# Reworked start-up of a hand-synchronised attention and MoE block: x loaded in halves, first projection copies moved to ScalarE, first stack fills shared by two DMA issuers

A Trainium2 kernel in raw Bass, reviewed for correctness before it was run.

## The reference

~~~python
import numpy as np
import jax
import jax.numpy as jnp
def _softmax(x, axis=-1):
    return jax.nn.softmax(x, axis=axis)
def _gelu(x):
    return jax.nn.gelu(x, approximate=True)
def _silu(x):
    return jax.nn.silu(x)
def _sigmoid(x):
    return jax.nn.sigmoid(x)
def _layernorm(x, axis=-1, eps=1e-05):
    m = jnp.mean(x, axis=axis, keepdims=True)
    v = jnp.var(x, axis=axis, keepdims=True)
    return (x - m) / jnp.sqrt(v + eps)
def _scatter_add(tgt, idx, src, axis=0):
    return tgt.at[idx].add(src)
def _segment_sum(src, seg, n):
    return jax.ops.segment_sum(src, seg, n)
kernel_name = 'mk_seq_preln_d1_jaxref_r4_d279df'
def setup_inputs(seed: int=0):
    np.random.seed(seed)
    _w = jnp.asarray
    def _L0_attn_setup():
        import jax, jax.numpy as jnp
        import numpy as np
        N_HEADS = 16
        def _rope_tables(C, d_head):
            i = jnp.arange(d_head // 2, dtype=jnp.float32)
            theta = jnp.power(10000.0, -2.0 * (i - 1.0) / d_head)
            ang = jnp.arange(C, dtype=jnp.float32)[:, None] * theta[None, :]
            return (jnp.cos(ang), jnp.sin(ang))
        def _rotate(t, cos, sin):
            te, to = (t[..., 0::2], t[..., 1::2])
            re = te * cos - to * sin
            ro = te * sin + to * cos
            return jnp.stack([re, ro], axis=-1).reshape(t.shape)
        key = jax.random.key(seed)
        k1, k2, k3 = jax.random.split(key, 3)
        B, C, D = (2, 512, 256)
        x = jax.random.normal(k1, (B, C, D), dtype=jnp.float32)
        Wqkv = jax.random.normal(k2, (D, 3 * D), dtype=jnp.float32) * 0.02
        Wout = jax.random.normal(k3, (D, D), dtype=jnp.float32) * 0.02
        bout = jnp.zeros((D,), dtype=jnp.float32)
        return {'x': x, 'Wqkv': Wqkv, 'Wout': Wout, 'bout': bout}
    _L0_attn_in = _L0_attn_setup()
    def _L0_ffn_setup():
        import jax, jax.numpy as jnp
        import numpy as np
        D_MODEL = 256
        EXPERT_DIM = 128
        N_EXPERTS = 8
        TOP_K = 2
        def _sq_relu(h):
            return jnp.square(jax.nn.relu(h))
        key = jax.random.key(seed)
        ks = jax.random.split(key, 6)
        s = 0.02
        x = jax.random.normal(ks[0], (2, 512, D_MODEL), dtype=jnp.float32)
        Ws1 = jax.random.normal(ks[1], (D_MODEL, EXPERT_DIM), dtype=jnp.float32) * s
        Ws2 = jax.random.normal(ks[2], (EXPERT_DIM, D_MODEL), dtype=jnp.float32) * s
        W1 = jax.random.normal(ks[3], (N_EXPERTS, D_MODEL, EXPERT_DIM), dtype=jnp.float32) * s
        W2 = jax.random.normal(ks[4], (N_EXPERTS, EXPERT_DIM, D_MODEL), dtype=jnp.float32) * s
        Wr = jax.random.normal(ks[5], (D_MODEL, N_EXPERTS), dtype=jnp.float32) * s
        return {'x': x, 'Ws1': Ws1, 'Ws2': Ws2, 'W1': W1, 'W2': W2, 'Wr': Wr}
    _L0_ffn_in = _L0_ffn_setup()
    _d = {'L0_attn_x': _L0_attn_in['x'], 'L0_attn_Wqkv': _L0_attn_in['Wqkv'], 'L0_attn_Wout': _L0_attn_in['Wout'], 'L0_attn_bout': _L0_attn_in['bout'], 'L0_ffn_Ws1': _L0_ffn_in['Ws1'], 'L0_ffn_Ws2': _L0_ffn_in['Ws2'], 'L0_ffn_W1': _L0_ffn_in['W1'], 'L0_ffn_W2': _L0_ffn_in['W2'], 'L0_ffn_Wr': _L0_ffn_in['Wr']}
    _x0 = _d['L0_attn_x']
    _d['L0_attn_x'] = jax.random.normal(jax.random.fold_in(jax.random.key(seed), 1), (8, 1024, 256), dtype=_x0.dtype)
    del _x0
    return _d
def reference(L0_attn_x, L0_attn_Wqkv, L0_attn_Wout, L0_attn_bout, L0_ffn_Ws1, L0_ffn_Ws2, L0_ffn_W1, L0_ffn_W2, L0_ffn_Wr):
    def _L0_attn_ref(x, Wqkv, Wout, bout):
        import jax, jax.numpy as jnp
        import numpy as np
        N_HEADS = 16
        def _rope_tables(C, d_head):
            i = jnp.arange(d_head // 2, dtype=jnp.float32)
            theta = jnp.power(10000.0, -2.0 * (i - 1.0) / d_head)
            ang = jnp.arange(C, dtype=jnp.float32)[:, None] * theta[None, :]
            return (jnp.cos(ang), jnp.sin(ang))
        def _rotate(t, cos, sin):
            te, to = (t[..., 0::2], t[..., 1::2])
            re = te * cos - to * sin
            ro = te * sin + to * cos
            return jnp.stack([re, ro], axis=-1).reshape(t.shape)
        B, C, D = x.shape
        H = N_HEADS
        dh = D // H
        qkv = x @ Wqkv
        q, k, v = jnp.split(qkv, 3, axis=-1)
        q = q.reshape(B, C, H, dh).transpose(0, 2, 1, 3)
        k = k.reshape(B, C, H, dh).transpose(0, 2, 1, 3)
        v = v.reshape(B, C, H, dh).transpose(0, 2, 1, 3)
        cos, sin = _rope_tables(C, dh)
        q_rot = _rotate(q, cos, sin)
        k_rot = _rotate(k, cos, sin)
        scale = 1.0 / jnp.sqrt(jnp.asarray(dh, dtype=x.dtype))
        num = jnp.exp(jnp.einsum('bhqd,bhkd->bhqk', q_rot, k_rot) * scale)
        den = jnp.sum(jnp.exp(jnp.einsum('bhqd,bhkd->bhqk', q, k) * scale), axis=-1, keepdims=True)
        attn = num / den
        causal = jnp.tril(jnp.ones((C, C), dtype=bool))
        attn = jnp.where(causal[None, None], attn, 0.0)
        y = jnp.einsum('bhqk,bhkd->bhqd', attn, v)
        y = y.transpose(0, 2, 1, 3).reshape(B, C, D)
        return y @ Wout + bout
    def _L0_ffn_ref(x, Ws1, Ws2, W1, W2, Wr):
        import jax, jax.numpy as jnp
        import numpy as np
        D_MODEL = 256
        EXPERT_DIM = 128
        N_EXPERTS = 8
        TOP_K = 2
        def _sq_relu(h):
            return jnp.square(jax.nn.relu(h))
        shape = x.shape
        xf = x.reshape(-1, D_MODEL)
        out_shared = _sq_relu(xf @ Ws1) @ Ws2
        logits = xf @ Wr
        top_vals, top_idx = jax.lax.top_k(logits, TOP_K)
        rw = jax.nn.softmax(top_vals.astype(jnp.float32), axis=-1).astype(x.dtype)
        onehot = jax.nn.one_hot(top_idx, N_EXPERTS, dtype=x.dtype)
        prob = jnp.einsum('tk,tke->te', rw, onehot)
        prob = jnp.trunc(prob)
        h = _sq_relu(jnp.einsum('td,edf->tef', xf, W1))
        y = jnp.einsum('tef,efd->ted', h, W2)
        out_routed = jnp.einsum('ted,te->td', y, prob)
        return (out_shared + out_routed).reshape(shape)
    x = L0_attn_x
    x = x + _L0_attn_ref(_layernorm(x, axis=-1), L0_attn_Wqkv, L0_attn_Wout, L0_attn_bout)
    x = x + _L0_ffn_ref(_layernorm(x, axis=-1), L0_ffn_Ws1, L0_ffn_Ws2, L0_ffn_W1, L0_ffn_W2, L0_ffn_Wr)
    return x
_drawn_inputs = setup_inputs
def setup_inputs(seed=0):
    import zlib
    import numpy as np
    out = dict(_drawn_inputs(seed))
    spreads = {'L0_attn_bout': (0.0, 0.1)}
    factors = {}
    for name, (base, spread) in spreads.items():
        noise = np.random.default_rng([zlib.crc32(name.encode()), seed]).standard_normal(out[name].shape)
        drawn = base * np.exp(spread * noise) if base else spread * noise
        out[name] = jnp.asarray(drawn.astype(out[name].dtype))
    for name, factor in factors.items():
        out[name] = (out[name] * factor).astype(out[name].dtype)
    return out
~~~

## The kernel before

This version passed the check below.

Parts that the change does not touch are left out, as marked.

~~~python
import concourse.bass as bass
from concourse import mybir
from contextlib import ExitStack
import numpy as np
F32 = mybir.dt.float32
BF16 = mybir.dt.bfloat16
I32 = mybir.dt.int32
ALU = mybir.AluOpType
ACT = mybir.ActivationFunctionType
AXIS_X = mybir.AxisListType.X
B, C, D = 8, 1024, 256
H, DH = 16, 16
HG = 4
G = H // HG
P = 128
NB = C // P
KC = D // P
E, F = 8, 128
HALF = C // 2
PARTS, TERMS = 3, 6
ROWS = TERMS * DH
EPS = 1e-5
SCALE = 1.0 / DH ** 0.5
RING = 3
Q_TERMS = (0, 0, 0, 1, 1, 2)
K_TERMS = (0, 1, 2, 0, 1, 0)
FILLS = 2 * TERMS
CHUNKS = [
# ... lines 29 to 34 left out
DIAGONALS = {2: [(0, 2, 512), (640, 1, 0)], 3: [(0, 2, 512), (768, 1, 0)], 4: [(0, 2, 384)]}
MASKS = {c: len(d) * HG for c, d in DIAGONALS.items()}
MASKS_UNIT = sum(MASKS.values())
# ... lines 38 to 43 left out
STEPS = unit_steps()
NSTEP = len(STEPS)
LAST_STEP = {c: max(s for s, x in enumerate(STEPS) if x[:2] == ("num", c)) for c in range(5)}
FIRST_DEN = next(s for s, x in enumerate(STEPS) if x[0] == "den")
FIRST_NUM = next(s for s, x in enumerate(STEPS) if x[0] == "num")
PIECES = [(0, 0), (0, 1), (1, 0), (1, 1), (2, 0), (2, 1), (2, 2), (3, 1), (3, 0), (3, 2), (4, 0), (4, 1)]
PV_STEPS = [
# ... lines 51 to 55 left out
PV_AT = [dict(zip(steps, PIECES)) for steps in PV_STEPS]
CHUNK_END = [(0, 1), (1, 1), (2, 2), (3, 2), (4, 1)]
Y_FIRST, Y_LAST = [(0, 0), (3, 0)], [(3, 1), (4, 1)]
TAKE_Y = [42, 41, 40, 41]
LOW_LAG = 3
RECIPROCALS = 27
SIDE = [
# ... lines 63 to 73 left out
IN_TWO = {("v", 0), ("v", 1), ("v", 2), ("v", 3), ("qk", 0), ("qk", 2)}
FFN = [("up", 0), ("up", 1), ("down", 0), ("up", 2), ("down", 1), ("up", 3), ("down", 2), ("down", 3)]
PAIR_OF = {1: 1, 2: 0}
LAST_TILES = [("route", 0), ("ffn", 0), ("ffn", 1), ("route", 1), ("ffn", 2), ("ffn", 3), ("route", 2),
              ("ffn", 4), ("ffn", 5), ("ffn", 6), ("ffn", 7)]
TILES = {"v": 4, "xt": 4, "qk": 4 * G, "norm": 4, "acc": 8, "t2": 4, "route": 3, "ffn": 8, "gen": 12 * E}
STATS2 = (1, 44)
STATS1 = {(1, 47): 0, (2, 7): 1, (2, 11): 2, (2, 14): 3, (2, 48): 4}
COPY = (1, 44)
GAP = (2, 36)
BRANCH = (3, 10)
# ... lines 85 to 88 left out
def block(nc, x, w_qkv, w_out, b_out, ws1, ws2, w1, w2, wr, cos_in, sin_in, out):
    x_v = x.rearrange("b (n p) d -> b p n d", p=P)
    out_v = out.rearrange("b (n p) d -> b p n d", p=P)
    scratch = nc.dram_tensor("qk_parts", (2, PARTS, 2, DH * HG, C), BF16, kind="Internal").ap()
    with ExitStack() as ctx:
        def sb(name, shape, dt=F32):
            return ctx.enter_context(nc.sbuf_tensor(name, shape, dt))
        def ps(name, shape):
            return ctx.enter_context(nc.psum_tensor(name, shape, F32))
        def sem(name):
            return ctx.enter_context(nc.semaphore(name))
# ... lines 100 to 142 left out
        routed_i = sb("routed_i", [1, 1], I32)
        gate = sb("gate", [P, 2 * P])
        w1_now = sb("w1_now", [P, KC, F])
        w2_now = sb("w2_now", [P, D])
        scores = ps("scores", [P, RING, 2 * HALF])
        y_ps = ps("y_ps", [P, HALF])
        side = ps("side", [P, HALF])[:, :]
        loaded = sem("loaded")
        tables_loaded = sem("tables_loaded")
        more_loaded = sem("more_loaded")
        consts = sem("consts")
        weights_ready = sem("weights_ready")
        x_loaded = sem("x_loaded")
        plain_sent = sem("plain_sent")
        rot_sent = sem("rot_sent")
        plain_stacked = [sem("plain_stacked0"), sem("plain_stacked1")]
        rot_stacked = [sem("rot_stacked0"), sem("rot_stacked1")]
        out_sent = sem("out_sent")
        scores_ready = sem("scores_ready")
        exp_done = sem("exp_done")
        masked = sem("masked")
        chunk_used = sem("chunk_used")
        y_ready = sem("y_ready")
        y_taken = sem("y_taken")
        spread_ready = sem("spread_ready")
        den_used = sem("den_used")
# ... lines 169 to 173 left out
        middle_ready = sem("middle_ready")
        low_ready = sem("low_ready")
        x_acc_used = sem("x_acc_used")
        x_copied = sem("x_copied")
        gap_ready = sem("gap_ready")
        gap_exped = sem("gap_exped")
        weight_ready = sem("weight_ready")
        hidden_ready = sem("hidden_ready")
        routed_ready = sem("routed_ready")
        expert_loaded = sem("expert_loaded")
        gate_ready = sem("gate_ready")
        out_ready = sem("out_ready")
        program = ctx.enter_context(nc.Block())
        MORE_LOADS = 13
        held = {e: sem(f"held_{e}") for e in ("sp", "pool", "pe", "dve")}
        def at1(b, per, k):
            return b * per + k + 1
        def score_tile(n):
            return scores[:, n % RING, :]
        def bank(n):
            n %= 2 * RING
            return scores[:, n // 2, n % 2 * HALF:(n % 2 + 1) * HALF]
        def at(b, per, k):
            return b * per + k
        stage = probs[:, 0, 0, 0:KC * 2 * D].rearrange("p (k n) -> p k n", k=KC)
        @program.sync
        def _(sp):
            w_qkv_v = w_qkv.rearrange("(k p) n -> p k n", p=P)
            sp.dma_start(x_in[:, :, :], x_v[0]).then_inc(x_loaded, 16)
            sp.dma_start(stage, w_qkv_v[:, :, 0:2 * D]).then_inc(loaded, 16)
            sp.dma_start(cos_sb[:, :], cos_in).then_inc(tables_loaded, 16)
            sp.dma_start(sin_sb[:, :], sin_in).then_inc(tables_loaded, 16)
            sp.dma_start(w_v[:, :, :], w_qkv_v[:, :, 2 * D:3 * D]).then_inc(more_loaded, 16)
            wo_v = w_out.rearrange("(p a j d) n -> a j d p n", p=2, a=2, j=HG)
            for a in range(2):
                for j in range(HG):
                    sp.dma_start(w_o[32 * j + DH * a:32 * j + DH * (a + 1), :, :], wo_v[a, j]).then_inc(more_loaded, 16)
            sp.dma_start(bias[:, :], b_out.rearrange("(a n) -> a n", a=1).to_broadcast([P, D])).then_inc(more_loaded, 16)
            sp.dma_start(ws1_sb[:, :, :], ws1.rearrange("(k p) f -> p k f", p=P)).then_inc(more_loaded, 16)
            sp.dma_start(ws2_sb[:, :], ws2).then_inc(more_loaded, 16)
            sp.dma_start(wr_sb[:, :, 0:E], wr.rearrange("(k p) e -> p k e", p=P)).then_inc(more_loaded, 16)
            def send_parts(b, g):
                parity = g % 2
                for half in range(2):
                    for kind, sent, stacked in ((0, plain_sent, plain_stacked), (1, rot_sent, rot_stacked)):
                        if half == 0 and not (isinstance(b, int) and b == 0 and g == 0):
                            sp.wait_ge(stacked[1 - parity], at(b, 2 * FILLS * 16, (g + parity) // 2 * FILLS * 16))
                            sp.sem_inc(held["sp"], 1)
                        sp.wait_ge(low_ready, at(b, 16, 4 * g + 2 * half + kind + 1))
                        sp.sem_inc(held["sp"], 1)
                        sp.dma_start(scratch[kind, :, :, :, half * HALF:(half + 1) * HALF].rearrange("c s r t -> (s r) c t"),
                                     parts[:, kind, :, :]).then_inc(sent, 16)
                        if half == 1:
                            if kind == 0 and not (isinstance(b, int) and b == 0 and g < 2):
                                sp.wait_ge(scores_ready, at(b, G * NSTEP, (g - 1) * NSTEP))
                                sp.sem_inc(held["sp"], 1)
                            fill_stacks(b, g, kind, sent, stacked)
            def fill_stacks(b, g, kind, sent, stacked):
                parity = g % 2
                sp.wait_ge(sent, at(b, 8 * 16, 2 * 16 * (g + 1)))
                sp.sem_inc(held["sp"], 1)
                src = scratch[kind].rearrange("c s (d h) t -> c s d (h t)", h=HG)
                for a, terms in enumerate((Q_TERMS, K_TERMS)):
                    for term, part in enumerate(terms):
                        sp.dma_start(stack[term:ROWS:TERMS, parity, kind, a, :], src[part, a]).then_inc(stacked[parity], 16)
            def batch(b, first, last):
                for g in range(G):
# ... lines 241 to 243 left out
                        send_parts(b + 1, 0)
                    if g == 1 and not last:
                        sp.wait_ge(x_copied, at(b, 1, 1))
                        sp.sem_inc(held["sp"], 1)
                        sp.dma_start(x_in[:, :, :], x_v[b + 1]).then_inc(x_loaded, 16)
                if not first:
                    for pair in range(G):
                        send_out(b - 1, pair)
            def send_out(b, g):
                sp.wait_ge(out_ready, at(b, G, g + 1))
                sp.sem_inc(held["sp"], 1)
                sp.dma_start(out_v[b][:, 2 * g:2 * g + 2, :], x_mid[:, 2 * g:2 * g + 2, :]).then_inc(out_sent, 16)
            sp.sem_inc(out_sent, 1)
            send_parts(0, 0)
            batch(0, True, False)
            with sp.Fori(1, B - 1) as b:
                batch(b, False, False)
            batch(B - 1, False, True)
            sp.wait_ge(taken["gen"], at1(B - 1, TILES["gen"], TILES["gen"]))
            for g in range(G):
                send_out(B - 1, g)
            sp.wait_ge(out_sent, at1(B, 16 * G, 0))
        @program.gpsimd
        def _(pool):
            nc.gpsimd.memset(ones[:, :], 1.0).then_inc(consts, 1)
            nc.gpsimd.memset(wr_sb[:, :, E:32], 0.0).then_inc(consts, 1)
            nc.gpsimd.memset(ident[:, :], 0.0).then_inc(consts, 1)
            nc.gpsimd.memset(swap[:, :], 0.0).then_inc(consts, 1)
            nc.gpsimd.memset(v_sb[:, :, :, :, :], 0.0).then_inc(consts, 1)
            pool.wait_ge(consts, 5)
            swap_v = swap[:, :].rearrange("p (u w v) -> p w u v", w=2, v=HG)
            for w in range(2):
# ... lines 276 to 280 left out
            def mask(b, g, c):
                for j in range(HG):
                    step = LAST_STEP[c] - (HG - 1 - j if c < 4 else 1 - j // 2)
                    pool.wait_ge(exp_done, at(b, G * NSTEP, g * NSTEP + step + 1))
                    pool.sem_inc(held["pool"], 1)
                    for col, n, stride in DIAGONALS[c]:
# ... lines 287 to 292 left out
                        nc.gpsimd.affine_select(out=v, in_=v, compare_op=ALU.is_ge, fill=0.0, base=0,
                                                pattern=pattern, channel_multiplier=-1).then_inc(masked, 1)
            def low_part(b, g, t):
                if t % 2 == 0:
                    pool.wait_ge(raw_ready, at(b, 8, 2 * g + t // 2 + 1))
                    nc.gpsimd.tensor_tensor(rot[:, :], raw[:, :], cos_sb[:, t // 2 * HALF:(t // 2 + 1) * HALF], ALU.mult)
                pool.wait_ge(middle_ready, at(b, 16, 4 * g + t + 1))
                nc.gpsimd.tensor_tensor(parts[:, t % 2, 2, :], rest[:, :], parts[:, t % 2, 1, :], ALU.subtract
                                        ).then_inc(low_ready, 1)
            def load_experts(b):
                pool.wait_ge(routed_ready, at(b, 1, 1))
                pool.sem_inc(held["pool"], 1)
                count = pool.value_load(routed_i[0:1, 0:1], min_val=0, max_val=C)
                with pool.If(count > 0):
                    with pool.Fori(0, E) as e:
                        pool.wait_ge(taken["gen"], at1(b, TILES["gen"], 0) + e * 12)
                        pool.sem_inc(held["pool"], 1)
                        pool.dma_start(w1_now[:, :, :], w1[bass.ds(e, 1)].rearrange("e (k p) f -> p (e k) f", p=P)
                                       ).then_inc(expert_loaded, 16)
                        pool.dma_start(w2_now[:, :], w2[bass.ds(e, 1)].rearrange("e f d -> f (e d)")
                                       ).then_inc(expert_loaded, 16)
                with pool.Else():
                    pool.sem_inc(expert_loaded, 32 * E)
            def batch(b, first, last):
                for g in range(G):
                    for s in range(NSTEP):
                        if (g, s) == COPY:
                            if not first:
                                pool.wait_ge(x_acc_used, at(b, 1, 0))
                            else:
                                pool.wait_ge(x_loaded, 16)
                            nc.gpsimd.tensor_tensor(x_acc[:, :, :], x_in[:, :, :],
                                                    bias[:, :].unsqueeze(1).to_broadcast([P, NB, D]), ALU.add
                                                    ).then_inc(x_copied, 1)
                        for c in DIAGONALS:
                            if s == LAST_STEP[c] + 1:
                                mask(b, g, c)
                        kind, t = SIDE[g].get(s - LOW_LAG, ("none", 0))
                        if kind == "qk" and runs("qk", g, first, last):
                            b1, g1 = (b, g + 1) if g < G - 1 else (b + 1, 0)
                            low_part(b1, g1, t)
                        if (g, s) == BRANCH and not first:
                            load_experts(b - 1)
            pool.wait_ge(loaded, 16)
            for k in range(KC):
                for g in range(G):
                    for a in range(2):
                        src = stage[:, k, a * D + g * HG * DH:a * D + (g + 1) * HG * DH].rearrange("p (h d) -> p d h", d=DH)
                        dst = w_qk[:, k, g, a * HG * DH:(a + 1) * HG * DH].rearrange("p (d h) -> p d h", h=HG)
                        last = nc.gpsimd.tensor_copy(dst, src)
            last.then_inc(weights_ready, 1)
            pool.wait_ge(tables_loaded, 32)
            for t in range(4):
                low_part(0, 0, t)
            pool.wait_ge(more_loaded, 16 * MORE_LOADS)
            batch(0, True, False)
            with pool.Fori(1, B - 1) as b:
                batch(b, False, False)
            batch(B - 1, False, True)
            load_experts(B - 1)
        @program.scalar
        def _(act):
            def batch(b, first):
                for g in range(G):
                    for s, step in enumerate(STEPS):
                        act_step(b, first, g, s, step)
                        if (g, s) == GAP and not first:
                            exp_gap(b - 1)
            def act_step(b, first, g, s, step):
                n = g * NSTEP + s
                act.wait_ge(scores_ready, at(b, G * NSTEP, n + 1))
                src = score_tile(n)
                if step[0] == "den":
                    _, j, i = step
                    if s == FIRST_DEN and not (first and g < 2):
                        act.wait_ge(den_used, at(b, G, g - 1))
                    nc.scalar.activation(src, src, ACT.Exp, scale=SCALE,
                                         accum_out=den[:, g % 2, i, j:j + 1]).then_inc(exp_done, 1)
# ... lines 371 to 373 left out
                if j == 0 and not (first and chunk < 2):
                    act.wait_ge(chunk_used, at(b, 5 * G, chunk - 1))
                if j == 0 and first and chunk < 2:
                    act.wait_ge(weights_ready, 1)
                if c < 4:
                    nc.scalar.activation(probs[:, chunk % 2, j, :], src, ACT.Exp, scale=SCALE).then_inc(exp_done, 1)
                else:
                    nc.scalar.activation(probs[:, chunk % 2, j:j + 2, 0:HALF], src.rearrange("p (a n) -> p a n", a=2),
                                         ACT.Exp, scale=SCALE).then_inc(exp_done, 1)
            def exp_gap(b):
                act.wait_ge(gap_ready, at(b, 1, 1))
                nc.scalar.activation(gap_exp[:, :], gap[:, :], ACT.Exp).then_inc(gap_exped, 1)
            batch(0, True)
            with act.Fori(1, B) as b:
                batch(b, False)
            exp_gap(B - 1)
        @program.tensor
        def _(pe):
            pe.wait_ge(consts, 8)
            def scores_step(b, first, g, s, step):
                n = g * NSTEP + s
                if n >= RING:
                    pe.wait_ge(exp_done, at(b, G * NSTEP, n - RING + 1))
                elif not first:
                    user = max(m for m in range(G * NSTEP) if m % RING == n)
# ... lines 399 to 439 left out
            def v_tile(b, t, i):
# ... lines 441 to 443 left out
                if i == 1:
                    mm.then_inc(full["v"], 1)
            def xt_tile(b, t, side=side):
                pe.wait_ge(xn_ready, at(b, 4, t + 1))
                for k in range(KC):
                    for i in range(2):
                        mm = nc.tensor.transpose(side[:, (2 * k + i) * P:(2 * k + i + 1) * P], xn[:, t % 2, i, k * P:(k + 1) * P],
                                                 ident[:, :])
                mm.then_inc(full["xt"], 1)
            def qk_tile(b, g, t, k, side=side):
                half = t // 2
                if t % 2 == 0:
                    if t == 0 and k == 0 and g == 0:
                        pe.wait_ge(taken["xt"], at(b, 4, 4))
                    mm = nc.tensor.matmul(side, w_qk[:, k, g, :], xnt[:, k, half * HALF:(half + 1) * HALF],
                                          start=k == 0, stop=k == KC - 1)
                    if k == 0:
                        return
                else:
                    pe.wait_ge(low_ready, at(b, 16, 4 * g + t))
                    for i in range(PARTS):
                        mm = nc.tensor.matmul(side, swap[:, :], parts[:, 0, i, :], start=i == 0, stop=i == PARTS - 1)
                mm.then_inc(full["qk"], 1)
            def norm_tile(b, pair, t, side=side):
                pe.wait_ge(spread_ready, at(b, 4, 2 * pair + t + 1))
                for i in range(NB // 2):
                    mm = nc.tensor.transpose(side[:, i * P:(i + 1) * P], spread[t][:, i * P:(i + 1) * P], ident[:, :])
                mm.then_inc(full["norm"], 1)
            def acc_tile(b, pair, t, side=side):
                if t == 0:
# ... lines 474 to 501 left out
            def ffn_tile(b, t, side=side):
# ... lines 503 to 507 left out
                else:
                    pe.wait_ge(hidden_ready, at(b, 4, pair + 1))
                    for i in range(2):
                        mm = nc.tensor.matmul(side[:, i * D:(i + 1) * D], hidden2[:, pair % 2, i * P:(i + 1) * P], ws2_sb[:, :],
                                              start=True, stop=True)
                mm.then_inc(full["ffn"], 1)
            def experts(b, before=()):
                pe.wait_ge(routed_ready, at(b, 1, 1))
                pe.sem_inc(held["pe"], 1)
                count = pe.value_load(routed_i[0:1, 0:1], min_val=0, max_val=C)
                with pe.If(count > 0):
# ... lines 519 to 521 left out
                    with pe.Fori(0, E) as e:
# ... lines 523 to 525 left out
                        for pair in range(4):
                            pe.wait_ge(gate_ready, at(b, 4 * E, pair + 1) + e * 4)
                            pe.wait_ge(taken["gen"], base + 3 * pair)
                            for i in range(2):
                                mm = nc.tensor.transpose(side[:, i * P:(i + 1) * P], gate[:, i * P:(i + 1) * P], ident[:, :])
                            mm.then_inc(full["gen"], 1)
                            pe.wait_ge(taken["gen"], base + (3 * pair + 1))
                            for k in range(KC):
                                mm = nc.tensor.matmul(side[:, 0:2 * P], w1_now[:, k, :], xn2t[:, k, 2 * pair * P:2 * (pair + 1) * P],
                                                      start=k == 0, stop=k == KC - 1)
                            mm.then_inc(full["gen"], 1)
                            pe.wait_ge(taken["gen"], base + (3 * pair + 2))
                            for i in range(2):
                                mm = nc.tensor.matmul(side[:, i * D:(i + 1) * D], hidden[:, i * P:(i + 1) * P], w2_now[:, :],
                                                      start=True, stop=True)
                            mm.then_inc(full["gen"], 1)
                with pe.Else():
                    pe.sem_inc(full["gen"], TILES["gen"])
# ... lines 544 to 578 left out
            def batch(b, first, last):
                before = [("qk", b, 3)] + ([] if first else [("ffn", b - 2, TILES["ffn"] - 1)])
                for g in range(G):
                    parity = g % 2
                    for s, step in enumerate(STEPS):
                        if s == FIRST_DEN:
                            pe.wait_ge(plain_stacked[parity], at(b, 2 * FILLS * 16, (g // 2 + 1) * FILLS * 16))
                        if s == FIRST_NUM:
                            pe.wait_ge(rot_stacked[parity], at(b, 2 * FILLS * 16, (g // 2 + 1) * FILLS * 16))
                        scores_step(b, first, g, s, step)
                        if s in PV_AT[g]:
                            heads_step(b, first, g, s)
                        before = side_step(b, first, last, g, s, before)
                        if (g, s) == BRANCH and not first:
                            experts(b - 1, before)
                            before = before + [("gen", b - 1, TILES["gen"] - 1)]
            for t in range(4):
                xt_tile(0, t, bank(t))
            pe.wait_ge(weights_ready, 1)
            for t in range(4):
                for k in range(KC if t % 2 == 0 else 1):
                    qk_tile(0, 0, t, k, bank(4 + t))
            pe.wait_ge(more_loaded, 16 * MORE_LOADS)
            batch(0, True, False)
            with pe.Fori(1, B - 1) as b:
                batch(b, False, False)
            batch(B - 1, False, True)
            last = B - 1
            for t in range(2):
                norm_tile(last, 1, t, bank(t))
            for t in range(4):
                acc_tile(last, 1, t, bank(2 + t))
            for t in range(4):
                t2_tile(last, t, bank(t))
            pe.wait_ge(taken["t2"], at(last, 4, 4))
            for n, (kind, t) in enumerate(LAST_TILES):
# ... lines 615 to 621 left out
        def _(dve):
            def settle():
                dve.drain()
            def inverse_root(n, var, result):
# ... lines 626 to 632 left out
                for i in range(3):
# ... lines 634 to 638 left out
                    settle()
            def block_stats(src, t):
                for i in (2 * t, 2 * t + 1):
                    nc.vector.bn_stats(stats[:, i, :], src[:, i, :])
            def layernorm_stats(which):
# ... lines 644 to 647 left out
                inverse_root(NB, mean_var[:, which, :, 1], rstd[:, which, :])
            def layernorm(src, which, t, ready):
                for i in range(2):
                    blk = 2 * t + i
# ... lines 652 to 654 left out
            def v_tile(b, first, t):
                if t == 0 and not first:
                    dve.wait_ge(chunk_used, at(b, 5 * G, 0))
                dve.wait_ge(full["v"], at(b, 4, t + 1))
                for a in range(2):
                    src = side.rearrange("p (i q a c) -> p i q a c", i=2, a=2, c=HG * DH)[:, :, :, a, :]
# ... lines 661 to 664 left out
                last.then_inc(taken["v"], 1)
            def xt_tile(b, t, side=side):
                dve.wait_ge(full["xt"], at(b, 4, t + 1))
                nc.vector.tensor_copy(xnt[:, :, 2 * t * P:(2 * t + 2) * P], side.rearrange("p (k n) -> p k n", k=KC)
                                      ).then_inc(taken["xt"], 1)
                if t < 2:
                    layernorm(x_in, 0, t + 2, xn_ready)
            def split(kind, src):
                nc.vector.tensor_copy(parts[:, kind, 0, :], src)
                settle()
                nc.vector.tensor_tensor(rest[:, :], src, parts[:, kind, 0, :], ALU.subtract)
            def middle(kind):
                settle()
                nc.vector.tensor_copy(parts[:, kind, 1, :], rest[:, :]).then_inc(middle_ready, 1)
            def qk_tile(b, g, t, very_first, side=side):
                half = t // 2
                cols = slice(half * HALF, (half + 1) * HALF)
                dve.wait_ge(full["qk"], at(b, 16, 4 * g + t + 1))
                if not (very_first and half == 0):
                    dve.wait_ge((plain_sent, rot_sent)[t % 2], at(b, 8 * 16, 16 * (2 * g + half)))
                if t % 2 == 0:
                    if not (very_first and t == 0):
                        dve.wait_ge(low_ready, at(b, 16, 4 * g + t))
                    nc.vector.tensor_copy(raw[:, :], side).then_inc(taken["qk"], 1)
                    dve.drain().then_inc(raw_ready, 1)
                    split(0, raw[:, :])
                    middle(0)
                else:
                    dve.wait_ge(low_ready, at(b, 16, 4 * g + t))
                    nc.vector.tensor_tensor(rest[:, :], side, sin_sb[:, cols], ALU.mult).then_inc(taken["qk"], 1)
                    settle()
                    nc.vector.tensor_tensor(rot[:, :], rot[:, :], rest[:, :], ALU.add)
                    settle()
                    split(1, rot[:, :])
                    middle(1)
# ... lines 700 to 703 left out
            def spread_reciprocals(lows):
                dve.wait_ge(low_ready, lows)
                for t in range(2):
                    blocks = slice((1 - t) * NB // 2, (2 - t) * NB // 2)
# ... lines 708 to 712 left out
            def take_y(b, g, t):
# ... lines 714 to 720 left out
                else:
                    nc.vector.tensor_tensor(y, y_ps[:, :], y, ALU.add).then_inc(y_taken, 1)
                settle()
            def norm_tile(b, pair, t, side=side):
                dve.wait_ge(full["norm"], at(b, 4, 2 * pair + t + 1))
                y = y_sb[:, pair, (1 - t) * HALF:(2 - t) * HALF]
                nc.vector.tensor_tensor(y, side, y, ALU.mult).then_inc(taken["norm"], 1)
            def acc_tile(b, pair, t, side=side):
                if pair == 0 and t == 0:
# ... lines 730 to 732 left out
                blocks = slice(2 * t, 2 * t + 2)
                dve.wait_ge(full["acc"], at(b, 8, 4 * pair + t + 1))
                src = side.rearrange("p (i d) -> p i d", i=2)
                into = x_mid if pair else x_acc
                nc.vector.tensor_tensor(into[:, blocks, :], src, x_acc[:, blocks, :], ALU.add).then_inc(taken["acc"], 1)
                if pair:
                    if t == 3:
# ... lines 740 to 743 left out
            def t2_tile(b, t, side=side):
                dve.wait_ge(full["t2"], at(b, 4, t + 1))
                nc.vector.tensor_copy(xn2t[:, :, 2 * t * P:(2 * t + 2) * P], side.rearrange("p (k n) -> p k n", k=KC)
                                      ).then_inc(taken["t2"], 1)
                if t < 2:
                    layernorm(x_mid, 1, t + 2, xn2_ready)
            def route_tile(b, t, side=side):
                dve.wait_ge(full["route"], at(b, TILES["route"], t + 1))
                if t == 0:
                    nc.vector.tensor_copy(logits_t[:, :], side[:, 0:2 * P]).then_inc(taken["route"], 1)
# ... lines 754 to 757 left out
                else:
                    nc.vector.tensor_reduce(routed[:, :], side[0:1, 0:NB], AXIS_X, ALU.add).then_inc(taken["route"], 1)
                    settle()
                    nc.vector.tensor_copy(routed_i[:, :], routed[:, :]).then_inc(routed_ready, 1)
                if t == 1:
# ... lines 763 to 765 left out
                    settle()
                    nc.vector.tensor_tensor(gap[:, :], top[:, :, 1], top[:, :, 0], ALU.subtract).then_inc(gap_ready, 1)
            def route(b):
                dve.wait_ge(gap_exped, at(b, 1, 1))
# ... lines 770 to 774 left out
            def ffn_tile(b, t, side=side):
                what, pair = FFN[t]
                dve.wait_ge(full["ffn"], at(b, TILES["ffn"], t + 1))
                if what == "up":
                    h = hidden2[:, pair % 2, :]
                    nc.vector.tensor_scalar(h, side[:, 0:2 * P], 0.0, None, ALU.max).then_inc(taken["ffn"], 1)
                    settle()
                    nc.vector.tensor_tensor(h, h, h, ALU.mult).then_inc(hidden_ready, 1)
                else:
                    y = x_mid[:, 2 * pair:2 * pair + 2, :]
# ... lines 785 to 787 left out
            def experts(b):
# ... lines 789 to 791 left out
                with dve.If(count > 0):
# ... lines 793 to 796 left out
                    with dve.Fori(0, E) as e:
                        base = at(b, TILES["gen"], 0) + e * 12
                        for pair in range(4):
# ... lines 800 to 803 left out
                            settle()
                            dve.wait_ge(full["gen"], base + (3 * pair + 1))
                            nc.vector.tensor_copy(gate[:, :], side[:, 0:2 * P]).then_inc(taken["gen"], 1)
                            settle()
                            dve.wait_ge(full["gen"], base + (3 * pair + 2))
                            nc.vector.scalar_tensor_tensor(hidden2[:, 0, :], side[:, 0:2 * P], 0.0, gate[:, :], ALU.max, ALU.mult)
                            settle()
                            nc.vector.tensor_tensor(hidden[:, :], hidden2[:, 0, :], hidden2[:, 0, :], ALU.mult
                                                    ).then_inc(taken["gen"], 1)
                            dve.wait_ge(full["gen"], base + (3 * pair + 3))
                            x = x_mid[:, 2 * pair:2 * pair + 2, :]
                            nc.vector.tensor_tensor(x, side.rearrange("p (i d) -> p i d", i=2), x, ALU.add
# ... lines 816 to 821 left out
            def batch(b, first, last):
                for g in range(G):
                    b0, g0 = (b, g - 1) if g else (b - 1, G - 1)
                    for s in range(NSTEP):
# ... lines 826 to 838 left out
                        if (g, s) in STATS1 and not last:
                            t0 = STATS1[g, s]
                            if t0 == 0:
                                dve.wait_ge(x_loaded, at(b, 16, 32))
                            if t0 < 4:
                                block_stats(x_in, t0)
                            else:
                                layernorm_stats(0)
                                for t0 in range(2):
                                    layernorm(x_in, 0, t0, xn_ready)
                        if s == TAKE_Y[g]:
                            take_y(b, g, 0)
                        if kind == "v":
                            v_tile(b, first, t)
                        elif kind == "xt":
                            xt_tile(b + 1, t)
                        elif kind == "qk":
                            b1, g1 = (b, g + 1) if g < G - 1 else (b + 1, 0)
                            qk_tile(b1, g1, t, False)
                        elif kind == "norm":
                            norm_tile(b - PAIR_OF[g], PAIR_OF[g], t)
                        elif kind == "acc":
                            acc_tile(b - PAIR_OF[g], PAIR_OF[g], t)
                        elif kind == "t2":
                            t2_tile(b - 1, t)
                        elif kind == "route":
                            if t == 2:
                                route(b - 1)
                            route_tile(b - 1, t)
                        elif kind == "ffn":
                            ffn_tile(b - 1, t)
                        if (g, s) == BRANCH and not first:
                            experts(b - 1)
                    take_y(b, g, 1)
            dve.sem_inc(taken["ffn"], 1)
            dve.sem_inc(taken["gen"], 1)
            dve.wait_ge(x_loaded, 16)
            for t in range(4):
                block_stats(x_in, t)
            layernorm_stats(0)
            for t in range(2):
                layernorm(x_in, 0, t, xn_ready)
            for t in range(4):
                xt_tile(0, t, bank(t))
            dve.wait_ge(tables_loaded, 32)
            for t in range(4):
                qk_tile(0, 0, t, True, bank(4 + t))
            batch(0, True, False)
            with dve.Fori(1, B - 1) as b:
                batch(b, False, False)
            batch(B - 1, False, True)
            last_b = B - 1
            reciprocals(last_b, G - 1)
            spread_reciprocals(at(last_b, 16, 16))
            for t in range(2):
                norm_tile(last_b, 1, t, bank(t))
            for t in range(4):
                acc_tile(last_b, 1, t, bank(2 + t))
            layernorm_stats(1)
# ... lines 898 to 906 left out
_INS = ['L0_attn_x', 'L0_attn_Wqkv', 'L0_attn_Wout', 'L0_attn_bout', 'L0_ffn_Ws1', 'L0_ffn_Ws2', 'L0_ffn_W1',
# ... lines 908 to 916 left out
def kernel(**inputs):
# ... lines 918 to 923 left out
    for name in _INS:
        a = _np.ascontiguousarray(inputs[name])
        arrays[f"in_{name}"] = a
        args.append(nc.dram_tensor(f"in_{name}", a.shape, _mybir.dt.from_np(a.dtype), kind="ExternalInput").ap())
    for name, a in zip(("cos", "sin"), rope_tables()):
        arrays[f"in_{name}"] = a
        args.append(nc.dram_tensor(f"in_{name}", a.shape, _mybir.dt.from_np(a.dtype), kind="ExternalInput").ap())
    args.append(nc.dram_tensor("out_0", (B, C, D), _mybir.dt.float32, kind="ExternalOutput").ap())
# ... lines 932 to 935 left out
~~~

## The change

The change shortens the serial path before the first score matmul of batch 0. The first x tile arrives as two DMAs so that statistics can start on the first half. ScalarE takes over the first PSUM evacuations. Both column halves of the plain projection are split before either rotated half, with idle `y_sb` serving as the second set of `raw`, `rot` and `rest`. Stores and stack fills for group 0 are divided between the SP and Activation queues, and the counters end the prologue at the values the steady-state batch code expects.

~~~diff
--- before.py
+++ after.py
@@ -151,9 +151,11 @@
         tables_loaded = sem("tables_loaded")
         more_loaded = sem("more_loaded")
         consts = sem("consts")
         weights_ready = sem("weights_ready")
+        x_first = sem("x_first")
         x_loaded = sem("x_loaded")
+        first_sent = [sem("first_sent0"), sem("first_sent1")]
         plain_sent = sem("plain_sent")
         rot_sent = sem("rot_sent")
         plain_stacked = [sem("plain_stacked0"), sem("plain_stacked1")]
         rot_stacked = [sem("rot_stacked0"), sem("rot_stacked1")]
@@ -182,8 +184,11 @@
         routed_ready = sem("routed_ready")
         expert_loaded = sem("expert_loaded")
         gate_ready = sem("gate_ready")
         out_ready = sem("out_ready")
+        raw_of = [raw[:, :], y_sb[:, 0, 0:HALF]]
+        rot_of = [rot[:, :], y_sb[:, 0, HALF:C]]
+        rest_of = [rest[:, :], y_sb[:, 1, 0:HALF]]
         program = ctx.enter_context(nc.Block())
         MORE_LOADS = 13
         held = {e: sem(f"held_{e}") for e in ("sp", "pool", "pe", "dve")}
         def at1(b, per, k):
@@ -198,9 +203,10 @@
         stage = probs[:, 0, 0, 0:KC * 2 * D].rearrange("p (k n) -> p k n", k=KC)
         @program.sync
         def _(sp):
             w_qkv_v = w_qkv.rearrange("(k p) n -> p k n", p=P)
-            sp.dma_start(x_in[:, :, :], x_v[0]).then_inc(x_loaded, 16)
+            sp.dma_start(x_in[:, 0:NB // 2, :], x_v[0][:, 0:NB // 2, :]).then_inc(x_first, 16)
+            sp.dma_start(x_in[:, NB // 2:NB, :], x_v[0][:, NB // 2:NB, :]).then_inc(x_loaded, 16)
             sp.dma_start(stage, w_qkv_v[:, :, 0:2 * D]).then_inc(loaded, 16)
             sp.dma_start(cos_sb[:, :], cos_in).then_inc(tables_loaded, 16)
             sp.dma_start(sin_sb[:, :], sin_in).then_inc(tables_loaded, 16)
             sp.dma_start(w_v[:, :, :], w_qkv_v[:, :, 2 * D:3 * D]).then_inc(more_loaded, 16)
@@ -252,10 +258,24 @@
             def send_out(b, g):
                 sp.wait_ge(out_ready, at(b, G, g + 1))
                 sp.sem_inc(held["sp"], 1)
                 sp.dma_start(out_v[b][:, 2 * g:2 * g + 2, :], x_mid[:, 2 * g:2 * g + 2, :]).then_inc(out_sent, 16)
+            def first_parts(kind, half, sent):
+                sp.dma_start(scratch[kind, :, :, :, half * HALF:(half + 1) * HALF].rearrange("c s r t -> (s r) c t"),
+                             parts[:, half, :, :]).then_inc(sent, 16)
             sp.sem_inc(out_sent, 1)
-            send_parts(0, 0)
+            for half in range(2):
+                sp.wait_ge(low_ready, half + 1)
+                first_parts(0, half, first_sent[half])
+            for half in range(2):
+                sp.wait_ge(first_sent[half], 16)
+            sp.sem_inc(plain_sent, 32)
+            src = scratch[0].rearrange("c s (d h) t -> c s d (h t)", h=HG)
+            for term, part in enumerate(Q_TERMS):
+                sp.dma_start(stack[term:ROWS:TERMS, 0, 0, 0, :], src[part, 0]).then_inc(plain_stacked[0], 16)
+            sp.wait_ge(low_ready, 4)
+            first_parts(1, 1, rot_sent)
+            fill_stacks(0, 0, 1, rot_sent, rot_stacked)
             batch(0, True, False)
             with sp.Fori(1, B - 1) as b:
                 batch(b, False, False)
             batch(B - 1, False, True)
@@ -319,8 +339,9 @@
                         if (g, s) == COPY:
                             if not first:
                                 pool.wait_ge(x_acc_used, at(b, 1, 0))
                             else:
+                                pool.wait_ge(x_first, 16)
                                 pool.wait_ge(x_loaded, 16)
                             nc.gpsimd.tensor_tensor(x_acc[:, :, :], x_in[:, :, :],
                                                     bias[:, :].unsqueeze(1).to_broadcast([P, NB, D]), ALU.add
                                                     ).then_inc(x_copied, 1)
@@ -341,10 +362,16 @@
                         dst = w_qk[:, k, g, a * HG * DH:(a + 1) * HG * DH].rearrange("p (d h) -> p d h", h=HG)
                         last = nc.gpsimd.tensor_copy(dst, src)
             last.then_inc(weights_ready, 1)
             pool.wait_ge(tables_loaded, 32)
-            for t in range(4):
-                low_part(0, 0, t)
+            for n in range(4):
+                half = n % 2
+                if n < 2:
+                    pool.wait_ge(raw_ready, half + 1)
+                    nc.gpsimd.tensor_tensor(rot_of[half], raw_of[half], cos_sb[:, half * HALF:(half + 1) * HALF], ALU.mult)
+                pool.wait_ge(middle_ready, n + 1)
+                nc.gpsimd.tensor_tensor(parts[:, half, 2, :], rest_of[half], parts[:, half, 1, :], ALU.subtract
+                                        ).then_inc(low_ready, 1)
             pool.wait_ge(more_loaded, 16 * MORE_LOADS)
             batch(0, True, False)
             with pool.Fori(1, B - 1) as b:
                 batch(b, False, False)
@@ -382,8 +409,22 @@
                                          ACT.Exp, scale=SCALE).then_inc(exp_done, 1)
             def exp_gap(b):
                 act.wait_ge(gap_ready, at(b, 1, 1))
                 nc.scalar.activation(gap_exp[:, :], gap[:, :], ACT.Exp).then_inc(gap_exped, 1)
+            for t in range(4):
+                act.wait_ge(full["xt"], t + 1)
+                nc.scalar.activation(xnt[:, :, 2 * t * P:(2 * t + 2) * P], bank(t).rearrange("p (k n) -> p k n", k=KC),
+                                     ACT.Copy).then_inc(taken["xt"], 1)
+            for half in range(2):
+                act.wait_ge(full["qk"], half + 1)
+                nc.scalar.activation(raw_of[half], bank(4 + half), ACT.Copy).then_inc(raw_ready, 1)
+            for half in range(2):
+                act.wait_ge(first_sent[half], 16)
+            src = scratch[0].rearrange("c s (d h) t -> c s d (h t)", h=HG)
+            for term, part in enumerate(K_TERMS):
+                act.dma_start(stack[term:ROWS:TERMS, 0, 0, 1, :], src[part, 1]).then_inc(plain_stacked[0], 16)
+            act.wait_ge(low_ready, 3)
+            act.dma_start(scratch[1, :, :, :, 0:HALF].rearrange("c s r t -> (s r) c t"), parts[:, 0, :, :]).then_inc(rot_sent, 16)
             batch(0, True)
             with act.Fori(1, B) as b:
                 batch(b, False)
             exp_gap(B - 1)
@@ -594,12 +635,19 @@
                             before = before + [("gen", b - 1, TILES["gen"] - 1)]
             for t in range(4):
                 xt_tile(0, t, bank(t))
             pe.wait_ge(weights_ready, 1)
-            for t in range(4):
-                for k in range(KC if t % 2 == 0 else 1):
-                    qk_tile(0, 0, t, k, bank(4 + t))
+            for t in (0, 2):
+                for k in range(KC):
+                    qk_tile(0, 0, t, k, bank(4 + t // 2))
+            for half in range(2):
+                pe.wait_ge(low_ready, half + 1)
+                for i in range(PARTS):
+                    mm = nc.tensor.matmul(bank(half), swap[:, :], parts[:, half, i, :], start=i == 0, stop=i == PARTS - 1)
+                mm.then_inc(full["qk"], 1)
             pe.wait_ge(more_loaded, 16 * MORE_LOADS)
+            pe.wait_ge(raw_ready, 2)
+            pe.wait_ge(taken["qk"], 4)
             batch(0, True, False)
             with pe.Fori(1, B - 1) as b:
                 batch(b, False, False)
             batch(B - 1, False, True)
@@ -675,17 +723,15 @@
                 nc.vector.tensor_tensor(rest[:, :], src, parts[:, kind, 0, :], ALU.subtract)
             def middle(kind):
                 settle()
                 nc.vector.tensor_copy(parts[:, kind, 1, :], rest[:, :]).then_inc(middle_ready, 1)
-            def qk_tile(b, g, t, very_first, side=side):
+            def qk_tile(b, g, t):
                 half = t // 2
                 cols = slice(half * HALF, (half + 1) * HALF)
                 dve.wait_ge(full["qk"], at(b, 16, 4 * g + t + 1))
-                if not (very_first and half == 0):
-                    dve.wait_ge((plain_sent, rot_sent)[t % 2], at(b, 8 * 16, 16 * (2 * g + half)))
+                dve.wait_ge((plain_sent, rot_sent)[t % 2], at(b, 8 * 16, 16 * (2 * g + half)))
                 if t % 2 == 0:
-                    if not (very_first and t == 0):
-                        dve.wait_ge(low_ready, at(b, 16, 4 * g + t))
+                    dve.wait_ge(low_ready, at(b, 16, 4 * g + t))
                     nc.vector.tensor_copy(raw[:, :], side).then_inc(taken["qk"], 1)
                     dve.drain().then_inc(raw_ready, 1)
                     split(0, raw[:, :])
                     middle(0)
@@ -853,9 +899,9 @@
                         elif kind == "xt":
                             xt_tile(b + 1, t)
                         elif kind == "qk":
                             b1, g1 = (b, g + 1) if g < G - 1 else (b + 1, 0)
-                            qk_tile(b1, g1, t, False)
+                            qk_tile(b1, g1, t)
                         elif kind == "norm":
                             norm_tile(b - PAIR_OF[g], PAIR_OF[g], t)
                         elif kind == "acc":
                             acc_tile(b - PAIR_OF[g], PAIR_OF[g], t)
@@ -871,19 +917,39 @@
                             experts(b - 1)
                     take_y(b, g, 1)
             dve.sem_inc(taken["ffn"], 1)
             dve.sem_inc(taken["gen"], 1)
-            dve.wait_ge(x_loaded, 16)
+            dve.wait_ge(x_first, 16)
             for t in range(4):
+                if t == 2:
+                    dve.wait_ge(x_loaded, 16)
                 block_stats(x_in, t)
             layernorm_stats(0)
-            for t in range(2):
+            for t in range(4):
+                if t >= 2:
+                    dve.wait_ge(full["xt"], t - 1)
                 layernorm(x_in, 0, t, xn_ready)
-            for t in range(4):
-                xt_tile(0, t, bank(t))
+            def first_split(half, src):
+                nc.vector.tensor_copy(parts[:, half, 0, :], src)
+                settle()
+                nc.vector.tensor_tensor(rest_of[half], src, parts[:, half, 0, :], ALU.subtract)
+                settle()
+                nc.vector.tensor_copy(parts[:, half, 1, :], rest_of[half]).then_inc(middle_ready, 1)
+            for half in range(2):
+                dve.wait_ge(raw_ready, half + 1)
+                first_split(half, raw_of[half])
             dve.wait_ge(tables_loaded, 32)
-            for t in range(4):
-                qk_tile(0, 0, t, True, bank(4 + t))
+            for half in range(2):
+                dve.wait_ge(full["qk"], half + 3)
+                dve.wait_ge(low_ready, half + 1)
+                nc.vector.tensor_tensor(rest_of[half], bank(half), sin_sb[:, half * HALF:(half + 1) * HALF], ALU.mult
+                                        ).then_inc(taken["qk"], 2)
+                settle()
+                nc.vector.tensor_tensor(rot_of[half], rot_of[half], rest_of[half], ALU.add)
+                settle()
+                dve.wait_ge(first_sent[half], 16)
+                first_split(half, rot_of[half])
+            dve.wait_ge(rot_sent, 32)
             batch(0, True, False)
             with dve.Fori(1, B - 1) as b:
                 batch(b, False, False)
             batch(B - 1, False, True)
~~~

## The check

The check is the build for the chip, then a run in the instruction-level simulator with its race detector on. The run must end, and the outputs must be finite and agree with the reference within bounds. The ways it can end:

A. it passes
B. a data race: two accesses to the same memory (SBUF, PSUM or DRAM) that nothing orders, a PSUM bank conflict among them
C. a semaphore race: a wait that different increments can meet, or an increment or clear that is not ordered with a wait and can change what the wait sees
D. deadlock or hang: instructions wait on each other for ever, whether the build finds the cycle, the simulator stops, or the run times out
E. NaN or inf turns up in an output or on the way
F. wrong values: finite, but they differ from the reference by more than the check allows
G. a read of memory that was never written or still holds another tile's data, or an access out of bounds
H. the build refuses the kernel: no space, an operand or instruction that the hardware rules do not allow, or a check of the builder such as low-precision accumulation
I. the chip stops the program with an error

## The review, before the run

Only the prologue and the state it hands to `batch(0, ...)` change, so the review follows each reused buffer and each counter up to that point.

**`parts`, now indexed by half.** This is the riskiest reuse, because the rotated split overwrites the plain parts of the same half.
- The plain readers on other engines are Pool, the PE swap matmul and the SP store.
- Before the rotated `first_split`, DVE waits `full["qk"], half + 3`, `low_ready, half + 1` and `first_sent[half], 16`, which covers all three.
- Pool rewrites `parts[:, half, 2, :]` only after `middle_ready` 3 or 4, which follows those waits.
- The next overwrite is in `qk_tile(0, 1, 0)`. The rotated stores come from ACT (half 0, after `low_ready` 3) and SP (half 1, after `low_ready` 4). `dve.wait_ge(rot_sent, 32)` needs both.

**`y_sb` as scratch.**
- Pool's last read of `rest_of[1]` precedes `low_ready` 4, then SP's store, then `rot_sent` 32, which DVE holds before any `take_y`.
- ACT's write of `raw_of[1]` is ordered by `raw_ready` 2.
- The in-place rotated add has a `settle()` on both sides.

**PSUM.**
- Transposes use banks 0–3, the projections banks 4 and 5, and the swaps banks 0 and 1.
- PE waits `taken["xt"]` 4 inside `qk_tile` before any projection, so ACT has emptied banks 0–3 before the swaps reuse two of them.
- The first three score tiles cover all six banks with no `exp_done` wait. PE holds `taken["xt"]` 4, `raw_ready` 2 (banks 4, 5) and `taken["qk"]` 4 (banks 0, 1) by then. No bank has two engines on it.

**`xn`, `xnt`, `x_in`.**
- `dve.wait_ge(full["xt"], t - 1)` frees slot t % 2 for t = 2 and 3.
- DVE no longer waits `full["xt"]` 4 itself. It waits `raw_ready`, which ACT raises after waiting `full["xt"]` 4 and `full["qk"]`, so later `xn` writes stay ordered.
- The first statistics cover blocks 0–3, exactly the first DMA. `x_loaded` guards t = 2.
- Pool's copy waits both halves. SP reloads `x_in` only after `x_copied`.

**DRAM scratch and stacks.**
- SP and ACT both wait both `first_sent` semaphores before reading `scratch[0]`.
- `fill_stacks` waits `rot_sent` 32 before reading `scratch[1]`.
- Group 1 overwrites the scratch only after `plain_stacked[0]` and `rot_stacked[0]` reach 192.

**Counts.**
- `plain_stacked[0]`: 6 SP plus 6 ACT DMAs × 16 = 192, the value PE waits for.
- `rot_sent`: 16 + 16 = 32, so neither DMA alone meets the wait.
- `plain_sent`: one `sem_inc` of 32 after both stores; group 1 waits 32.
- `raw_ready` 2, `middle_ready` 4, `low_ready` 4, `full["qk"]` 4, `taken["qk"]` 2 + 2 = 4, `taken["xt"]` 4. All match the old totals.
- `x_loaded` is 16 and then 32, matching `at(b, 16, 32)`.
- Where the incrementing engine changes, the hand-over is ordered. DVE has waited `raw_ready` 2 before raising it to 3, and PE has waited `taken["xt"]` 4 before DVE raises it to 5.

**Deadlock.** ACT's copies feed PE's projections and then ACT's raw copies. Those feed DVE's split, Pool, and SP, PE and DVE. ACT's later waits (`first_sent`, `low_ready` 3) depend only on work that needs nothing further from ACT. There is no cycle.

**Numerics and shapes.** A ScalarE Copy computes in fp32, as the Trainium skill's "ScalarE: Activation LUTs" states, so the three-part split sees the same values. The cos, sin and scratch column slices all follow `half`. Shapes match the replaced copies.

**Least trusted.** `.then_inc(taken["qk"], 2)` sits on a DVE instruction, while the skill's overview says compute semaphores step by 1. Standalone `sem_inc` with larger values already exists (`full["gen"]` by 96), so an add of 2 probably encodes, but no visible engine instruction did it before. The new DMAs also follow waits without the `held` increment used elsewhere. Their waits are constants, and nothing visible makes that increment necessary for ordering.

A 77%, B 6%, C 5%, D 2%, E 1%, F 2%, G 1%, H 5%, I 1%

Forecast: A

## The result

The version passed the check. It also gave the right result on a Trainium2 chip.

## Which parts matter

Each of these was run through the same check:

- the change without its part at lines 202 to 257 (from `sp.dma_start(x_in[:, :, :], x_v[0]).then_inc(x_loaded, 16)`) of the kernel before: deadlocked ("DeadlockException: Deadlock detected! / simulate(): machine quiescent with 57 timeline(s) still parked — deadlock: /   core 0 I-1741: parked on SemWait { wait: SyncWait { sync_type: semaphore, id: 125, ant_name: Some("xt_full"), wait_mode: sem_ge_imm, wait_value: Some(1), wait_reg: None }, receive_overhead_ns: 8 }")
- the change without its part at lines 386 to 602 (from `batch(0, True)`) of the kernel before: deadlocked ("DeadlockException: Deadlock detected! / simulate(): machine quiescent with 40 timeline(s) still parked — deadlock: /   core 0 I-1731: parked on SemWait { wait: SyncWait { sync_type: semaphore, id: 116, ant_name: Some("scores_ready"), wait_mode: sem_ge_imm, wait_value: Some(1), wait_reg: None }, receive_overhead_ns: 4 }")

## Why

The prologue holds because each reused buffer has a wait, direct or through a chain, and each counter that the printed later waits use reaches `batch(0, ...)` at the value the older code left.

**`parts`.** Each half is written twice, first plain and then rotated. Three other engines use the plain copy: Pool's subtract, PE's swap matmul and SP's store. Before the second `first_split`, DVE waits `full["qk"], half + 3`, `low_ready, half + 1` and `first_sent[half], 16`, one for each. Without the last wait, DVE could overwrite `parts` while SP's store was still reading it. The later overwrite by group 1 is held by `dve.wait_ge(rot_sent, 32)`, which needs both the ACT store and the SP store.

**PSUM banks 0 and 1.** They hold transposes, then the swap products, then the first score tile. The wait for `taken["xt"]` at 4 inside `qk_tile` comes before any swap. `pe.wait_ge(taken["qk"], 4)` comes before `batch(0, True, False)`. That line holds the opening score steps until DVE's `sin_sb` products have read the banks. The step order is in left-out lines, so whether those steps need that line is not pinned down.

**`y_sb` as scratch.** Pool's last read of `rest_of[1]` precedes the fourth `low_ready`. SP's rotated store follows that, and DVE waits for the store before any `take_y`.

**Split fills.** SP and ACT each issue six plain fills into `plain_stacked[0]`, and 12 × 16 = 192 is PE's wait. Both issuers wait for both `first_sent` semaphores first, so neither reads a half of `scratch[0]` that has not landed. With one shared semaphore, waiting for less than the total could have mixed the two stores.

**Counts.** Two ACT copies raise `raw_ready` to 2. Two projections and two swaps raise `full["qk"]` to 4. Two DVE products with `.then_inc(taken["qk"], 2)` raise `taken["qk"]` to 4. An increment of 1 would have left it at 2 and parked PE at its new wait. That variant was not run.

The two partial runs show that the engines' parts depend on each other.

- **SP part removed.** The old load raises only `x_loaded`, and nothing raises `x_first`. DVE's first data wait, `dve.wait_ge(x_first, 16)`, stands before its statistics and every `layernorm`. PE's first `xt_tile` therefore gets no `xn_ready`, and no transpose raises `full["xt"]`. The reported waiter on `xt_full` at 1 is best read as ACT's `act.wait_ge(full["xt"], t + 1)` with t = 0, its first wait. DVE has a wait for the same value, but it comes after `x_first`.
- **ACT and PE parts removed.** PE runs its four `xt_tile` calls and then meets the wait for `taken["xt"]` in its first `qk_tile`, ahead of any score. The new DVE prologue no longer copies those transposes, and ACT's copies are gone, so nobody raises it. ACT goes straight to `batch(0, True)`, and the reported wait on `scores_ready` at 1 matches its first step. DVE separately waits for a `raw_ready` that nothing raises before that wait.

Neither run takes out one ordering wait alone, so they do not show which waits are necessary. `pe.wait_ge(raw_ready, 2)` may be redundant, since Pool waits for `raw_ready` before it raises the `low_ready` that PE has already waited for. No run shown measures the time saved.

## On a chip

A simulator pass covers one model of timing; the Trainium skill's "PSUM — Partial Sum Buffer" says the hardware does not arbitrate a bank collision but raises an error, so the waits around the reused banks must hold under real timing too. The version did give the right result on a Trainium2 chip, which is also evidence that the DVE increment of 2 and the DMAs issued from ACT work there. How many chip runs were made is not shown.

## The review in hindsight

The forecast was right. The step that decided it was the walk over each reused buffer to its next writer, above all the three waits before the rotated `first_split` and PE's hold on `taken["xt"]`, `raw_ready` and `taken["qk"]` before the first scores. The count table then closed the hand-over to the loop: 192, 32, 2 and 4 all match what the later waits assume.

The place it trusted least, `.then_inc(taken["qk"], 2)`, was a fair doubt given the guidance it cited. The pass and the chip run show that this increment is accepted in this kernel. Its second doubt, the waits without a `held` increment, also came to nothing: with constant wait values in the prologue, the check accepted them.

The deadlock paragraph traced the chain ACT to PE to DVE to Pool correctly. The two partial runs fit it: with ACT's and PE's parts or SP's part taken back, the run deadlocks.

## What to carry to other kernels

When a prologue is spread over more engines, add up each semaphore that the steady loop waits on at the point where the loop takes over, and check that the total equals what those waits assume. Treat producer and consumer edits on different engines as one change: here, taking back the SP part alone, or the ACT and PE parts together, deadlocked the kernel. For a buffer or bank given a second use, list every reader and writer of the first use and find the wait, the chain of waits or the explicit drain that orders each before the second use. When one semaphore counts several DMAs in flight together, wait for their full total or give each transfer its own semaphore.
